# A change to a kernel

A Trainium2 kernel in Tile. Each change is traced through the code before it is run; then its result is given, and at the end why.

## The inputs

From the reference program:

~~~python
kernel_name = 'mk_seq_postln_d2_jaxref_r8_8b5587'
~~~

The reference program's inputs, by name, type and shape:

~~~text
L0_attn_x: float32 [16, 256, 128]
L0_attn_Wq: float32 [128, 128]
L0_attn_Wk: float32 [128, 128]
L0_attn_Wv: float32 [128, 128]
L0_attn_Eq: float32 [129, 8]
L0_attn_Ek: float32 [129, 8]
L0_attn_Ev: float32 [129, 8]
L0_ffn_Wqkv: float32 [6, 128, 3072]
L0_ffn_q_scale: float32 [6, 64]
L0_ffn_k_scale: float32 [6, 64]
L0_ffn_Wo: float32 [6, 1024, 128]
L0_ffn_ln_g: float32 [6, 128]
L0_ffn_ln_b: float32 [6, 128]
L0_ffn_W1: float32 [6, 128, 682]
L0_ffn_b1: float32 [6, 682]
L0_ffn_W2: float32 [6, 341, 128]
L0_ffn_b2: float32 [6, 128]
L1_attn_Wqkv: float32 [128, 384]
L1_attn_bqkv: float32 [384]
L1_attn_Wout: float32 [128, 128]
L1_attn_bout: float32 [128]
L1_ffn_gate_w: float32 [128, 8]
L1_ffn_w1: float32 [8, 128, 64]
L1_ffn_b1: float32 [8, 64]
L1_ffn_w2: float32 [8, 64, 128]
L1_ffn_b2: float32 [8, 128]
~~~

## The kernel

This version passes the check below. Parts that the changes do not touch are left out, as marked.

~~~python
import math
from contextlib import ExitStack
from types import SimpleNamespace
import numpy as np
import concourse.bass as bass
import concourse.tile as tile
from concourse import mybir
from concourse.masks import make_identity
from concourse._compat import with_exitstack
F32 = mybir.dt.float32
AF = mybir.ActivationFunctionType
ALU = mybir.AluOpType
AX = mybir.AxisListType
PSUM = bass.MemoryType.PSUM
DRAM = bass.MemoryType.DRAM
P = 128
NB, S, D = 16, 256, 128
NT = S // P
H, HD = 16, 8
# ... lines 20 to 26 stand in the diff
DI = 341
WIN = 32
QK_SCALE = 8.0
NE, EC = 8, 64
LN_EPS = 1e-5
NEG = -1e30
ENGINES = (
    mybir.EngineType.PE,
    mybir.EngineType.Activation,
    mybir.EngineType.DVE,
    mybir.EngineType.Pool,
)
def shape_constants():
    f = np.float32
    c = {}
    r = np.arange(NREL)[:, None]
# ... lines 43 to 60 stand in the diff
    t = np.arange(S, dtype=f)
    fr = t[:, None] * inv_freq[None, :]
    fr = np.concatenate([fr, fr], -1)
    base = ((half + f(0.4 * DH)) / f(1.4 * DH)).astype(f)
    power = (t - f(S // 2)) / f(WIN // 2)
    scale = np.power(base[None, :], power[:, None]).astype(f)
    scale = np.concatenate([scale, scale], -1)
    inv = (f(1.0) / scale).astype(f)
    sign = np.where(np.arange(DH) < DH // 2, f(-1), f(1))[None, :]
    cos, sin = np.cos(fr).astype(f), np.sin(fr).astype(f) * sign
    rot = np.stack([cos * scale, sin * scale, cos * inv, sin * inv])
    c["rot"] = np.ascontiguousarray(
        rot.reshape(4, NT, P, DH).transpose(2, 0, 1, 3).reshape(P, 4 * NT * DH)
    ).astype(f)
    i = np.arange(P)[:, None]
    j = np.arange(2 * WIN)[None, :]
    seen = (j >= i % WIN) & (j <= i % WIN + WIN)
    c["band1"] = np.where(seen, f(0), f(NEG))
    c["band0"] = np.where(seen & ((i >= WIN) | (j >= WIN)), f(0), f(NEG))
    c["hmask"] = np.tile(np.repeat(np.eye(4, dtype=f), HD, axis=0), (4, 1))
    causal = np.where(np.arange(S)[None, :] <= np.arange(S)[:, None], f(0), f(10000.0))
    c["causal"] = np.ascontiguousarray(
        causal.reshape(NT, P, S).transpose(1, 0, 2).reshape(P, NT * S)
    )
    es = np.zeros((NE, NE // 2, 2, EC), f)
    for e in range(NE):
        es[e, e // 2, e % 2, :] = 1
    c["esel"] = es.reshape(NE, (NE // 2) * 2 * EC)
    low = (np.arange(NE)[None, :] < np.arange(NE)[:, None]).astype(f)
    c["lower"] = np.ascontiguousarray(np.tile(low.reshape(1, -1), (P, 1)))
    return {k: np.ascontiguousarray(v, dtype=f) for k, v in c.items()}
def bcast(ap, shape):
    return ap.to_broadcast(list(shape))
@with_exitstack
def transformer_kernel(ctx: ExitStack, tc: tile.TileContext, I, out: bass.AP):
    nc = tc.nc
    V, A, G, T = nc.vector, nc.scalar, nc.gpsimd, nc.tensor
# ... lines 98 to 105 stand in the diff
        return p2.tile([P, 1024], F32, name="big")
    def small():
        return p1.tile([P, 512], F32, name="small")
    flip = [0]
    def evac(o, i):
        flip[0] += 1
        if flip[0] % 3:
            A.copy(o, i)
        else:
            V.tensor_copy(o, i)
    ident = const.tile([P, P], F32, name="ident")
    make_identity(nc, ident)
    mhalf = const.tile([P, 1], F32, name="mhalf")
    V.memset(mhalf, -0.5)
    xb = [xp.tile([P, NT, D], F32, name=f"xb{b}") for b in range(NB)]
    def inv_sqrt(o, i):
        G.tensor_tensor(o, i, bcast(mhalf, i.shape), ALU.pow)
    def layernorm(o, i):
        st = lnp.tile([P, 6], F32, name="ln_st")
        V.bn_stats(st, i)
        mv = lnp.tile([P, 2], F32, name="ln_mv")
        V.bn_aggr(mv, st)
        ve = lnp.tile([P, 1], F32, name="ln_ve")
        V.tensor_scalar_add(ve, mv[:, 1:2], LN_EPS)
        rs = lnp.tile([P, 1], F32, name="ln_rs")
        inv_sqrt(rs, ve)
        V.tensor_scalar(o, i, mv[:, 0:1], rs, ALU.subtract, ALU.mult)
    def load_weights(i, what):
        if what in "qkv":
            at = "qkv".index(what) * INNER
            t = wq.tile([P, INNER], F32, name=f"w_{what}")
# ... lines 137 to 150 left out
    def load_layer(i):
        return {what: load_weights(i, what) for what in ("q", "k", "v", "o", "w1", "w2")}
    def in_order(first):
        last = {}
        for ins in list(nc.cur_bb.bb.instructions)[first:]:
            if ins.engine not in ENGINES:
                continue
            if ins.engine in last:
                tc.add_manual_dep(
                    ins,
                    last[ins.engine].name,
                    mybir.DependencyInfo(
                        mybir.DependencyClass.NoSync, mybir.DependencyReason.DATA
                    ),
                    reason="order",
                )
            last[ins.engine] = ins
    env = SimpleNamespace(
        big=big,
        small=small,
        evac=evac,
        ident=ident,
        inv_sqrt=inv_sqrt,
        layernorm=layernorm,
        load_layer=load_layer,
# ... lines 176 to 182 stand in the diff
        causal_attention(tc, I, xa, xb, env)
        experts(tc, I, xa, out, env)
# ... lines 185 to 228 stand in the diff
                hi = su.tile([1, HD], F32, name=f"r_{n}hi")
                nc.sync.dma_start(lo, I[f"L0_attn_{n}"][0:P])
                nc.sync.dma_start(hi, I[f"L0_attn_{n}"][P:NREL])
                em[n] = (lo, hi)
            for n in ("c_asc", "c_desc"):
                lo = su.tile([P, NEXT], F32, name=f"r_{n}lo")
                hi = su.tile([1, NEXT], F32, name=f"r_{n}hi")
# ... lines 236 to 281 stand in the diff
            last = NEXT - first - NREL
# ... lines 283 to 505 stand in the diff
    big, small, evac, ident = env.big, env.small, env.evac, env.ident
    HF = DH // 2
    NP = H // 2
    with ExitStack() as octx:
        cst = octx.enter_context(tc.tile_pool(name="w_cst", bufs=1))
        rot = cst.tile([P, 4, NT, DH], F32, name="w_rot")
        nc.sync.dma_start(rot, I["rot"].rearrange("p (a t d) -> p a t d", a=4, t=NT))
# ... lines 513 to 517 left out
        for n in ("q", "k"):
            sc[n] = cst.tile([P, DEPTH, DH], F32, name=f"w_{n}s")
            nc.sync.dma_start(
                sc[n].rearrange("p i d -> p (i d)"),
                I[f"L0_ffn_{n}_scale"].rearrange("i d -> (i d)").partition_broadcast(P),
            )
        b2 = cst.tile([P, DEPTH, D], F32, name="w_b2")
        nc.sync.dma_start(
            b2.rearrange("p i d -> p (i d)"),
            I["L0_ffn_b2"].rearrange("i d -> (i d)").partition_broadcast(P),
# ... lines 528 to 531 left out
        with nc.allow_non_contiguous_dma(reason="small vectors, one element per partition"):
# ... lines 533 to 541 left out
        one = octx.enter_context(tc.tile_pool(name="a_one", bufs=1))
        two = octx.enter_context(tc.tile_pool(name="a_two", bufs=2))
        thr = octx.enter_context(tc.tile_pool(name="a_thr", bufs=3))
        fou = octx.enter_context(tc.tile_pool(name="a_fou", bufs=4))
        NTL = NB * NT
        N = DEPTH * NTL
        weights = [layer0] + [dict() for _ in range(DEPTH - 1)]
        tabs = [None] * DEPTH
        st = [dict() for _ in range(N)]
        xin, xs_of, kT_of, ffn = {}, {}, {}, {}
# ... lines 552 to 581 left out
        def tables(i):
            tabs[i] = {}
            for n, at in (("q", 0), ("k", 2)):
                s_ = sc[n][:, i, :]
# ... lines 586 to 599 left out
        def inputs(m):
            i, b, t = where(m)
            if t == 0:
# ... lines 603 to 605 left out
                xs = thr.tile([P, NT, P + DH], F32, name="a_xs")
# ... lines 607 to 617 left out
        def project(m, j):
# ... lines 619 to 646 left out
        def lengths(m):
            ss = two.tile([P, 2, H], F32, name="a_ss")
# ... lines 649 to 651 left out
        def normalise(m):
            ss = st[m]["ss"]
# ... lines 654 to 659 left out
        def project_v(m):
            i, b, t = where(m)
            xs = xs_of[i, b]
            va = thr.tile([P, 2, NP, DH], F32, name="a_va")
            vb = thr.tile([P, 2, NP, DH], F32, name="a_vb")
            wv = weights[i]["v"].rearrange("p (c e d) -> p c e d", c=NP, e=2)
# ... lines 666 to 688 left out
        def turn(m, j):
            i, b, t = where(m)
            if j == 0:
                dst = two.tile([P, NP, P], F32, name="a_qT")
# ... lines 693 to 733 left out
        def exponentials(m, h0, h1):
            s_ = st[m]
            for h in range(h0, h1):
                A.activation(
                    s_["pr"][:, h],
                    s_["pr"][:, h],
                    AF.Exp,
                    bias=s_["nb"][:, h : h + 1],
                    accum_out=s_["den"][:, h : h + 1],
                )
        def turn_weights(m):
            pT = two.tile([P, NP, P], F32, name="a_pT")
            pr = st[m]["pr"].rearrange("p (c s) k -> p c (s k)", c=NP)
            for c in range(2):
                ps = small().rearrange("p (c s) -> p c s", c=4)
                for k in range(4):
                    T.transpose(ps[:, k, :], pr[:, 4 * c + k, :], ident)
                A.copy(pT[:, 4 * c : 4 * c + 4], ps)
            st[m]["pT"] = pT
# ... lines 753 to 813 left out
        W = 2 * S
# ... lines 815 to 830 left out
            for k, x in enumerate(f["tiles"]):
# ... lines 832 to 912 left out
        first = len(nc.cur_bb.bb.instructions)
# ... lines 914 to 917 left out
        for at in range(N + 9):
# ... lines 919 to 922 left out
def causal_attention(tc, I, xa, xb, env):
    nc = tc.nc
    V, A, G, T = nc.vector, nc.scalar, nc.gpsimd, nc.tensor
    big, small, evac, ident = env.big, env.small, env.evac, env.ident
    layernorm = env.layernorm
    scale = 1.0 / math.sqrt(HD)
    NU = 8
    with ExitStack() as ctx:
        cst = ctx.enter_context(tc.tile_pool(name="c_cst", bufs=1))
        two = ctx.enter_context(tc.tile_pool(name="c_two", bufs=2))
# ... lines 933 to 939 left out
        hmask = cst.tile([P, 4], F32, name="c_hmask")
# ... lines 941 to 945 left out
        bias = cst.tile([P, 2], F32, name="c_bias")
# ... lines 947 to 949 left out
        spread = [cst.tile([P, NT, H, 32], F32, name=f"c_spread{k}") for k in range(3)]
        for v in spread:
            G.memset(v, 0.0)
        st = {}
# ... lines 954 to 957 left out
        def norm(b):
            for t in range(NT):
                layernorm(xb[b][:, t, :], st[b]["y"][:, t, :])
        def turn(b):
            ps = small()
            for t in range(NT):
                T.transpose(ps[:, t * P : (t + 1) * P], xb[b][:, t, :], ident)
            xT = two.tile([P, S], F32, name="c_xT")
            A.copy(xT, ps[:, 0:S])
            st[b]["xT"] = xT
# ... lines 968 to 1006 left out
        def heads(u):
            lc, ap, x = u // 4, u // 2 % 2, u % 2
            return lc, [8 * ap + 4 * k + 2 * x + j for k in range(2) for j in range(2)]
# ... lines 1010 to 1040 left out
        def exponentials(b, u):
            lc, hs = heads(u)
            lg, nb = st[b, u, "lg"]
            for j, h in enumerate(hs):
                A.activation(
                    lg[:, j],
                    lg[:, j],
                    AF.Exp,
                    bias=nb[:, j : j + 1],
                    scale=-1.0,
                    accum_out=st[b, lc]["den"][:, h : h + 1],
                )
        def turn_weights(b, u):
            lc, hs = heads(u)
            lg, _ = st.pop((b, u, "lg"))
            pT = st[b, lc]["pT"]
            for mc in range(NT):
                ps = small().rearrange("p (k j s) -> p k j s", k=2, j=2)
                for j in range(4):
                    T.transpose(ps[:, j // 2, j % 2], lg[:, j, mc * P : (mc + 1) * P], ident)
                h0, x0 = hs[0] // 8 * 8, hs[0] % 4
                o = pT[:, mc, h0 : h0 + 8, :].rearrange("p (k j) s -> p k j s", k=2)
                o = o[:, :, x0 : x0 + 2]
                if mc == 0:
                    A.copy(o, ps)
                else:
                    V.tensor_copy(o, ps)
# ... lines 1068 to 1092 left out
            V.tensor_mul(oT, s_["po"][:, 0:P], rT)
# ... lines 1094 to 1104 left out
        AHEAD = {0: join, 1: norm, 3: turn, 4: project, 5: project_v}
        first = len(nc.cur_bb.bb.instructions)
        for step in AHEAD.values():
            step(0)
        N = NB * NU
        for at in range(N + 9):
# ... lines 1111 to 1126 left out
    V, A, G, T = nc.vector, nc.scalar, nc.gpsimd, nc.tensor
    big, small, evac, ident = env.big, env.small, env.evac, env.ident
    layernorm = env.layernorm
# ... lines 1130 to 1135 left out
        two = ctx.enter_context(tc.tile_pool(name="e_two", bufs=2))
        thr = ctx.enter_context(tc.tile_pool(name="e_thr", bufs=3))
# ... lines 1138 to 1251 left out
    arrays, args = {}, {}
    for name, a in given.items():
        arrays[f"in_{name}_dram"] = a
        args[name] = nc.dram_tensor(
            f"in_{name}_dram", a.shape, mybir.dt.from_np(a.dtype), kind="ExternalInput"
        ).ap()
    shape, dtype = _OUT
# ... lines 1259 to 1265 left out
~~~

## The check

Each version is built for the chip and then run in the instruction-level simulator with its race detector on. The run must end, and the outputs must be finite and agree with the reference within bounds. A version can fail by a data race, a semaphore race, a deadlock, NaN or inf, wrong values, a read of memory that it has not written, or a refusal by the build. The simulator fills memory that was never written with NaN and refuses most reads of bytes that still belong to an earlier tile. Tile gives a tile its slot at its first write; tiles of one tag take their slots in the order in which the code first writes them, while other ready work may be reordered; a deadlock over slots is found when the kernel is built.

## Change 1, to the kernel above

~~~diff
--- before.py
+++ after.py
@@ -20,7 +20,7 @@
 MAXD = 64
 NREL = 2 * MAXD + 1
 NEXT = 2 * S - 1
-NTAB = 2 * S - 16
+NTAB = 2 * P - 4
 DEPTH = 6
 DH = 64
 INNER = H * DH
@@ -43,18 +43,16 @@
     u = np.clip(np.arange(NEXT) - (S - 1), -MAXD, MAXD)[None, :] + MAXD
     c["c_asc"] = (r == u).astype(f)
     c["c_desc"] = np.ascontiguousarray(c["c_asc"][:, ::-1])
-    sel = np.zeros((HD, 16, 16, HD), f)
+    sel = np.zeros((HD, 4, 4, 4, HD), f)
     for d in range(HD):
-        for g in range(16):
-            sel[d, g, g, d] = 1
-    c["sel"] = sel.reshape(HD, 16 * P)
-    ss = np.zeros((16, HD, 8, P), f)
-    for j in range(16):
-        for g in range(8):
-            ss[j, :, g, 16 * g + j] = 1
-    c["sumsel"] = ss.reshape(P, 8 * P)
-    c["seld"] = np.tile(np.eye(HD, dtype=f), (16, 1))
-    c["dmask"] = np.repeat(np.eye(16, dtype=f), HD, axis=0)
+        for g in range(4):
+            sel[d, g, :, g, d] = 1
+    c["sel"] = sel.reshape(HD, 4 * P)
+    pick = np.zeros((4, 4, HD, 4, 4, HD), f)
+    for d in range(HD):
+        for g in range(4):
+            pick[:, :, d, g, g, d] = 1
+    c["pick"] = pick.reshape(P, P)
     c["anti"] = np.ascontiguousarray(np.eye(P, dtype=f)[::-1])
     half = np.arange(0, DH, 2, dtype=f)
     inv_freq = (f(1.0) / np.power(f(10000.0), half / f(DH))).astype(f)
@@ -98,8 +96,6 @@
     const = ctx.enter_context(tc.tile_pool(name="const", bufs=1))
     xp = ctx.enter_context(tc.tile_pool(name="xp", bufs=1))
     lnp = ctx.enter_context(tc.tile_pool(name="lnp", bufs=4))
-    wp = ctx.enter_context(tc.tile_pool(name="wp", bufs=2))
-    wq = ctx.enter_context(tc.tile_pool(name="wq", bufs=1))
     p2 = ctx.enter_context(tc.tile_pool(name="p2", bufs=2, space=PSUM))
     p1 = ctx.enter_context(tc.tile_pool(name="p1", bufs=4, space=PSUM))
     def big():
@@ -176,7 +172,10 @@
         load_weights=load_weights,
         in_order=in_order,
     )
-    layer0 = relative_attention(tc, I, xb, env)
+    relative_attention(tc, I, xb, env)
+    wp = ctx.enter_context(tc.tile_pool(name="wp", bufs=2))
+    wq = ctx.enter_context(tc.tile_pool(name="wq", bufs=1))
+    layer0 = load_layer(0)
     with tc.tile_pool(name="xap", bufs=1) as xap:
         xa = [xap.tile([P, NT, D], F32, name=f"xa{b}") for b in range(NB)]
         local_layers(tc, I, xa, xb, layer0, env)
@@ -185,44 +184,49 @@
 def relative_attention(tc, I, xb, env):
     nc = tc.nc
     V, A, G, T = nc.vector, nc.scalar, nc.gpsimd, nc.tensor
-    big, small, evac, ident = env.big, env.small, env.evac, env.ident
+    big, small, ident = env.big, env.small, env.ident
     layernorm = env.layernorm
     scale = 1.0 / HD**0.5
+    NU = 8
+    C0 = P - 4
+    E0 = MAXD - 4
     with ExitStack() as ctx:
         tab = ctx.enter_context(tc.tile_pool(name="r_tab", bufs=1))
-        xin = ctx.enter_context(tc.tile_pool(name="r_xin", bufs=2))
+        xin = ctx.enter_context(tc.tile_pool(name="r_xin", bufs=3))
         def load_x(b):
             t = xin.tile([P, NT, D], F32, name="r_x")
             nc.sync.dma_start(t, I["L0_attn_x"][b].rearrange("(t p) f -> p t f", p=P))
             return t
-        x_next = load_x(0)
-        wv = tab.tile([P, D], F32, name="r_wv")
-        nc.sync.dma_start(wv, I["L0_attn_Wv"])
-        dmask = tab.tile([P, 16], F32, name="r_dmask")
-        nc.sync.dma_start(dmask, I["dmask"])
-        seld = tab.tile([P, HD], F32, name="r_seld")
-        nc.sync.dma_start(seld, I["seld"])
-        wrep, wpad = {}, {}
+        xs = {0: load_x(0), 1: load_x(1)}
+        w = {}
+        for n in "qkv":
+            w[n] = tab.tile([P, D], F32, name=f"r_w{n}")
+            nc.sync.dma_start(w[n], I[f"L0_attn_W{n}"])
+        mask4 = tab.tile([P, 4], F32, name="r_mask4")
+        nc.sync.dma_start(mask4, I["hmask"])
+        pick = tab.tile([P, 4, 32], F32, name="r_pick")
+        nc.sync.dma_start(pick, I["pick"].rearrange("p (g m) -> p g m", g=4))
+        wrep = {}
+        for n in "qk":
+            wrep[n] = tab.tile([P, H, 4, HD], F32, name=f"r_wrep{n}")
+            G.tensor_copy(
+                wrep[n],
+                bcast(w[n].rearrange("p (h d) -> p h d", h=H).unsqueeze(2), (P, H, 4, HD)),
+            )
         tq = tab.tile([P, NTAB], F32, name="r_tq")
         tk = tab.tile([P, NTAB], F32, name="r_tk")
-        pp = tab.tile([P, NT, S], F32, name="r_pp")
-        tv = tab.tile([P, 384, HD], F32, name="r_tv")
+        tqc = [tab.tile([P, P - 4], F32, name=f"r_tqc{k}") for k in range(2)]
+        tkc = [tab.tile([P, P - 4], F32, name=f"r_tkc{k}") for k in range(2)]
+        eqb = tab.tile([P, 2], F32, name="r_eqb")
+        ekb = tab.tile([P, 2], F32, name="r_ekb")
+        pp = tab.tile([P, P], F32, name="r_pp")
+        ppc = tab.tile([P, MAXD], F32, name="r_ppc")
+        tv = tab.tile([P, P, HD], F32, name="r_tv")
+        tvc = tab.tile([P, MAXD, HD], F32, name="r_tvc")
+        evs = tab.tile([P, NT, HD], F32, name="r_evs")
         with tc.tile_pool(name="r_setup", bufs=1) as su, tc.tile_pool(
             name="r_dram", bufs=1, space=DRAM
         ) as dr:
-            for n, src in (("q", "L0_attn_Wq"), ("k", "L0_attn_Wk")):
-                w = su.tile([P, D], F32, name=f"r_w{n}")
-                nc.sync.dma_start(w, I[src])
-                wrep[n] = tab.tile([P, H, 16, HD], F32, name=f"r_wrep{n}")
-                V.tensor_copy(
-                    wrep[n],
-                    bcast(w.rearrange("p (h d) -> p h d", h=H).unsqueeze(2), (P, H, 16, HD)),
-                )
-                wpad[n] = tab.tile([P, 4, 4, 32], F32, name=f"r_wpad{n}")
-                G.memset(wpad[n], 0.0)
-                G.tensor_copy(
-                    wpad[n][:, :, :, 0:HD], w.rearrange("p (a g d) -> p g a d", a=4, g=4)
-                )
             em, cc = {}, {}
             for n in ("Eq", "Ek"):
                 lo = su.tile([P, HD], F32, name=f"r_{n}lo")
@@ -236,46 +240,52 @@
                 nc.sync.dma_start(lo, I[n][0:P])
                 nc.sync.dma_start(hi, I[n][P:NREL])
                 cc[n] = (lo, hi)
-            sel = su.tile([HD, 16, P], F32, name="r_sel")
-            nc.sync.dma_start(sel, I["sel"].rearrange("d (g m) -> d g m", g=16))
-            sumsel = su.tile([P, 8, P], F32, name="r_sumsel")
-            nc.sync.dma_start(sumsel, I["sumsel"].rearrange("p (g m) -> p g m", g=8))
-            tkq = su.tile([P, NTAB], F32, name="r_tkq")
-            def toeplitz(dst, n, c):
+            sel = su.tile([HD, 4, P], F32, name="r_sel")
+            nc.sync.dma_start(sel, I["sel"].rearrange("d (g m) -> d g m", g=4))
+            ones = su.tile([HD, 1], F32, name="r_ones")
+            V.memset(ones, 1.0)
+            anti = su.tile([P, P], F32, name="r_anti")
+            nc.sync.dma_start(anti, I["anti"])
+            def extended(n, c):
                 ps = small()
                 T.matmul(ps[0:HD, 0:NEXT], lhsT=em[n][0], rhs=cc[c][0], start=True, stop=False)
                 T.matmul(ps[0:HD, 0:NEXT], lhsT=em[n][1], rhs=cc[c][1], start=False, stop=True)
                 ext = su.tile([HD, NEXT], F32, name=f"r_ext{n}{c}")
                 V.tensor_copy(ext, ps[0:HD, 0:NEXT])
+                return ext
+            def toeplitz(dst, ext):
                 ps = small()
-                for j in range(16):
+                for j in range(4):
+                    o = S - 1 - C0 - j
                     T.matmul(
                         ps[:, 0:NTAB],
                         lhsT=sel[:, j, :],
-                        rhs=ext[:, 15 - j : 15 - j + NTAB],
+                        rhs=ext[:, o : o + NTAB],
                         start=(j == 0),
-                        stop=(j == 15),
+                        stop=(j == 3),
                     )
-                V.tensor_copy(dst, ps[:, 0:NTAB])
-            toeplitz(tq, "Eq", "c_asc")
-            toeplitz(tkq, "Ek", "c_asc")
-            toeplitz(tk, "Ek", "c_desc")
-            prod = su.tile([P, NTAB], F32, name="r_prod")
-            V.tensor_mul(prod, tq, tkq)
-            for mc in range(NT):
-                ps = small()
-                for g in range(8):
-                    o = 240 - P * mc - 16 * g
-                    T.matmul(
-                        ps[:, 0:S],
-                        lhsT=sumsel[:, g, :],
-                        rhs=prod[:, o : o + S],
-                        start=(g == 0),
-                        stop=(g == 7),
-                    )
-                V.tensor_copy(pp[:, mc, :], ps[:, 0:S])
-            anti = su.tile([P, P], F32, name="r_anti")
-            nc.sync.dma_start(anti, I["anti"])
+                V.tensor_scalar_mul(dst, ps[:, 0:NTAB], -scale)
+                return ps
+            extq, extk = extended("Eq", "c_asc"), extended("Ek", "c_asc")
+            ps = toeplitz(tq, extq)
+            V.tensor_copy(eqb[:, 0:1], ps[:, 0:1])
+            V.tensor_copy(eqb[:, 1:2], ps[:, NTAB - 1 : NTAB])
+            toeplitz(tk, extended("Ek", "c_desc"))
+            V.tensor_copy(ekb[:, 0:1], tk[:, 0:1])
+            V.tensor_copy(ekb[:, 1:2], tk[:, NTAB - 1 : NTAB])
+            for k in range(2):
+                q0, k0 = (0, P) if k == 0 else (P, 0)
+                qe, ke = (0, NTAB - 1) if k == 0 else (NTAB - 1, 0)
+                V.tensor_scalar_sub(tqc[k], tq[:, q0 : q0 + P - 4], tq[:, qe : qe + 1])
+                V.tensor_scalar_sub(tkc[k], tk[:, k0 : k0 + P - 4], tk[:, ke : ke + 1])
+            prod = su.tile([HD, NEXT], F32, name="r_prod")
+            V.tensor_mul(prod, extq, extk)
+            ps = small()
+            T.matmul(ps[0:1, 0:NEXT], lhsT=ones, rhs=prod, start=True, stop=True)
+            frow = su.tile([1, NEXT], F32, name="r_frow")
+            V.tensor_scalar_mul(frow, ps[0:1, 0:NEXT], -scale)
+            fx = dr.tile([1, NEXT], F32, name="r_fx")
+            nc.sync.dma_start(fx, frow)
             ev = I["L0_attn_Ev"]
             evx = dr.tile([NEXT, HD], F32, name="r_evx")
             first = S - 1 - MAXD
@@ -283,223 +293,424 @@
             nc.sync.dma_start(evx[0:first], bcast(ev[0:1], (first, HD)))
             nc.sync.dma_start(evx[first : first + NREL], ev)
             nc.sync.dma_start(evx[first + NREL : NEXT], bcast(ev[NREL - 1 : NREL], (last, HD)))
-            win = su.tile([P, 384 * HD], F32, name="r_win")
-            nc.sync.dma_start(
-                win, bass.AP(evx.tensor, evx.offset, [[HD, P], [1, 384 * HD]])
-            )
-            tvf = tv.rearrange("p s d -> p (s d)")
-            for i in range(384 * HD // 512):
-                ps = small()
-                T.matmul(
-                    ps, lhsT=anti, rhs=win[:, i * 512 : (i + 1) * 512], start=True, stop=True
-                )
-                V.tensor_copy(tvf[:, i * 512 : (i + 1) * 512], ps)
+            def windows(n, src, d, width, parts):
+                t = su.tile([P, width], F32, name=f"r_win{n}")
+                for p0, p1, o in parts:
+                    nc.sync.dma_start(
+                        t[p0:p1],
+                        bass.AP(
+                            src.tensor, src.offset + d * (o + p0), [[d, p1 - p0], [1, width]]
+                        ),
+                    )
+                return t
+            whole = ((0, P, P),)
+            corner = ((0, MAXD, 2 * P), (MAXD, P, MAXD))
+            fe = su.tile([P, 1], F32, name="r_fe")
+            ee = su.tile([P, HD], F32, name="r_ee")
+            for k in range(2):
+                rows, e = slice(MAXD * k, MAXD * k + MAXD), (NREL - 1) * k
+                u = (NEXT - 1) * k
+                nc.sync.dma_start(fe[rows], fx[0:1, u : u + 1].rearrange("a b -> (a b)").partition_broadcast(MAXD))
+                nc.sync.dma_start(ee[rows], ev[e].partition_broadcast(MAXD))
+                nc.sync.dma_start(evs[:, 1 - k], ev[e].partition_broadcast(P))
+            for dst, n, src, d, width, parts, end in (
+                (tv.rearrange("p s d -> p (s d)"), "v", evx, HD, P * HD, whole, None),
+                (tvc.rearrange("p s d -> p (s d)"), "vc", evx, HD, MAXD * HD, corner, ee),
+                (pp, "p", fx, 1, P, whole, None),
+                (ppc, "pc", fx, 1, MAXD, corner, fe),
+            ):
+                win = windows(n, src, d, width, parts)
+                for i in range(0, width, 512):
+                    n_ = min(512, width - i)
+                    ps = small()
+                    T.matmul(
+                        ps[:, 0:n_], lhsT=anti, rhs=win[:, i : i + n_], start=True, stop=True
+                    )
+                    if end is None:
+                        V.tensor_copy(dst[:, i : i + n_], ps[:, 0:n_])
+                    else:
+                        V.tensor_sub(
+                            dst[:, i : i + n_].rearrange("p (s d) -> p s d", d=d),
+                            ps[:, 0:n_].rearrange("p (s d) -> p s d", d=d),
+                            bcast(end.unsqueeze(1), (P, n_ // d, d)),
+                        )
         one = ctx.enter_context(tc.tile_pool(name="r_one", bufs=1))
         two = ctx.enter_context(tc.tile_pool(name="r_two", bufs=2))
-        layer0 = None
-        for b in range(NB):
-            x = x_next
-            if b + 1 < NB:
-                x_next = load_x(b + 1)
-            if b == 1:
-                layer0 = env.load_layer(0)
+        thr = ctx.enter_context(tc.tile_pool(name="r_thr", bufs=3))
+        spread = [one.tile([P, 2, NT, H, 32], F32, name=f"r_spread{k}") for k in range(2)]
+        rqs = [one.tile([P, H, NT, 2, P], F32, name=f"r_rq{k}") for k in range(2)]
+        for k in range(2):
+            G.memset(spread[k], 0.0)
+            G.memset(rqs[k], 0.0)
+        st = {b: {} for b in range(NB)}
+        def turn(b):
             ps = small()
             for t in range(NT):
-                T.transpose(ps[:, t * P : (t + 1) * P], x[:, t, :], ident)
+                T.transpose(ps[:, t * P : (t + 1) * P], xs[b][:, t, :], ident)
             xT = two.tile([P, S], F32, name="r_xT")
-            V.tensor_copy(xT, ps[:, 0:S])
-            qk = {}
-            for n in ("q", "k"):
-                ps = big().rearrange("p (g s) -> p g s", g=4)
-                for g in range(4):
-                    T.matmul(
-                        ps[:, g, :],
-                        lhsT=wpad[n][:, g].rearrange("p a d -> p (a d)"),
-                        rhs=xT,
-                        start=True,
-                        stop=True,
-                    )
-                qk[n] = one.tile([P, 4, S], F32, name=f"r_{n}P")
-                A.copy(qk[n], ps)
+            A.copy(xT, ps[:, 0:S])
+            st[b]["xT"] = xT
+        def project(b):
+            ps = small()
+            for j, n in enumerate("qk"):
+                T.matmul(
+                    ps[:, j * S : (j + 1) * S], lhsT=w[n], rhs=st[b]["xT"], start=True, stop=True
+                )
+            q = two.tile([P, S], F32, name="r_q")
+            A.copy(q, ps[:, 0:S])
+            k = two.tile([P, S], F32, name="r_k")
+            A.mul(k, ps[:, S : 2 * S], -scale)
+            qe = two.tile([P, S], F32, name="r_qe")
+            for t in range(NT):
+                L = slice(t * P, (t + 1) * P)
+                G.tensor_scalar(qe[:, L], q[:, L], eqb[:, t : t + 1], None, ALU.add)
+            st[b].update(q=q, k=k, qe=qe)
+        def spread_k(b, lc):
+            ks = one.tile([P, 4, 2, P], F32, name=f"r_ks{lc}")
+            k, mc = st[b]["k"], 1 - lc
+            m4 = bcast(mask4.unsqueeze(2), (P, 4, P))
+            G.tensor_mul(ks[:, :, 0], bcast(k[:, lc * P : (lc + 1) * P].unsqueeze(1), (P, 4, P)), m4)
+            ke = two.tile([P, P], F32, name="r_ke")
+            G.tensor_scalar(ke, k[:, mc * P : (mc + 1) * P], ekb[:, mc : mc + 1], None, ALU.add)
+            G.tensor_mul(ks[:, :, 1], bcast(ke.unsqueeze(1), (P, 4, P)), m4)
+            st[b]["ks", lc] = ks
+        def project_v(b):
             ps = small()
             for t in range(NT):
                 T.matmul(
                     ps[:, t * P : (t + 1) * P],
-                    lhsT=xT[:, t * P : (t + 1) * P],
-                    rhs=wv,
+                    lhsT=st[b]["xT"][:, t * P : (t + 1) * P],
+                    rhs=w["v"],
                     start=True,
                     stop=True,
                 )
-            v = one.tile([P, NT, D], F32, name="r_v")
-            A.copy(v.rearrange("p t f -> p (t f)"), ps[:, 0 : NT * D])
-            kd = one.tile([P, H, S], F32, name="r_kd")
-            for h0 in range(0, H, 4):
-                ps = big()
-                for h in range(4):
+            v = spread[b % 2]
+            for t in range(NT):
+                i = ps[:, t * P : (t + 1) * P].rearrange("p (a q d) -> p a q d", a=4, q=4)
+                for kind in range(2):
+                    o = v[:, kind, t]
+                    o = bass.AP(o.tensor, o.offset, [list(o.ap[0]), [128, 4], [40, 4], [1, HD]])
+                    if kind == 0:
+                        V.tensor_copy(o, i)
+                    else:
+                        e = evs[:, t].unsqueeze(1).unsqueeze(1)
+                        V.tensor_add(o, i, bcast(e, (P, 4, 4, HD)))
+            st[b]["v"] = v
+        def diagonal(b, n):
+            ps = big()
+            xr = st[b]["xT"].rearrange("p (u r i) -> p u r i", r=4, i=16)
+            for h in range(H):
+                for r in range(4):
                     T.matmul(
-                        ps[:, h * S : (h + 1) * S],
-                        lhsT=wrep["k"][:, h0 + h].rearrange("p j d -> p (j d)"),
-                        rhs=xT,
+                        ps[32 * r : 32 * r + 32, 64 * h : 64 * h + 64],
+                        lhsT=wrep[n][:, h].rearrange("p j d -> p (j d)"),
+                        rhs=xr[:, :, r, :],
                         start=True,
                         stop=True,
                     )
-                V.tensor_mul(
-                    kd[:, h0 : h0 + 4, :].rearrange("p h (g j) -> p (h g) j", j=16),
-                    ps.rearrange("p (a j) -> p a j", j=16),
-                    bcast(dmask.unsqueeze(1), (P, 64, 16)),
-                )
-            for lc in range(NT):
-                L = slice(lc * P, (lc + 1) * P)
-                qd = one.tile([P, H, P], F32, name="r_qd")
-                for h0 in range(0, H, 8):
-                    ps = big()
-                    for h in range(8):
-                        T.matmul(
-                            ps[:, h * P : (h + 1) * P],
-                            lhsT=wrep["q"][:, h0 + h].rearrange("p j d -> p (j d)"),
-                            rhs=xT[:, L],
-                            start=True,
-                            stop=True,
-                        )
-                    V.tensor_mul(
-                        qd[:, h0 : h0 + 8, :].rearrange("p h (g j) -> p (h g) j", j=16),
-                        ps.rearrange("p (a j) -> p a j", j=16),
-                        bcast(dmask.unsqueeze(1), (P, 64, 16)),
+            d = one.tile([P, H, NT, 2, 4, 4], F32, name="r_d")
+            V.tensor_mul(
+                d.rearrange("p h t s g i -> p (h t s g) i"),
+                ps.rearrange("p (a i) -> p a i", i=4),
+                bcast(mask4.unsqueeze(1), (P, 256, 4)),
+            )
+            st[b]["d", n] = d
+        def chunk(table, d, c):
+            ps = big()
+            for g in range(4):
+                for x in range(2):
+                    at = 8 * c + 4 * x + g
+                    r, s_ = at // 4 % 4, at // 16
+                    o = C0 - 4 * at
+                    rows = slice(32 * r, 32 * r + 32)
+                    T.matmul(
+                        ps[:, 512 * x + 128 * g : 512 * x + 128 * g + 128],
+                        lhsT=table[rows, o : o + P],
+                        rhs=d[rows].rearrange("p h t s g i -> p (h t) s g i")[:, :, s_, g, :],
+                        start=True,
+                        stop=True,
                     )
-                rk = one.tile([P, NT, H, P], F32, name="r_rk")
-                for mc in range(NT):
-                    for g0 in range(0, 8, 4):
-                        ps = big().rearrange("p (g h j) -> p g h j", g=4, h=H)
-                        for g in range(4):
-                            lg = 8 * lc + g0 + g
-                            o = P * mc - 16 * lg + 240
+            return ps
+        def corners(ps, tables, d, halves, upper, phase):
+            for g in range(4):
+                for r in range(4):
+                    k = (r + phase) % 2
+                    t, s_ = halves[k]
+                    at = 4 * r + g
+                    rows = slice(32 * r, 32 * r + 32)
+                    o0 = 64 * (k ^ upper)
+                    T.matmul(
+                        ps[o0 : o0 + 64, 64 * at : 64 * at + 64],
+                        lhsT=tables[k][rows, E0 - 4 * at : E0 - 4 * at + 64],
+                        rhs=d[rows, :, t, s_, g, :],
+                        start=True,
+                        stop=True,
+                    )
+        def rq_chunk(b, c):
+            ps = chunk(tq, st[b]["d", "k"], c)
+            o = rqs[b % 2].rearrange("p h t k m -> p (h t) k m")[:, :, 0, 32 * c : 32 * c + 32]
+            A.copy(
+                o.rearrange("p a (g i) -> p g a i", i=4),
+                ps.rearrange("p (g a i) -> p g a i", g=8, i=4),
+            )
+        def rq_corners(b, phase):
+            if phase == 0:
+                st[b]["rqc"] = big()
+            ps = st[b]["rqc"]
+            corners(ps, tqc, st[b]["d", "k"], ((1, 0), (0, 1)), 1, phase)
+            if phase == 1:
+                for t in range(NT):
+                    rows = slice(MAXD * (1 - t), MAXD * (1 - t) + MAXD)
+                    o = rqs[b % 2][rows, :, t, 1, MAXD * t : MAXD * t + MAXD]
+                    A.copy(
+                        o.rearrange("p h (g i) -> p g h i", i=4),
+                        ps[rows].rearrange("p (g h i) -> p g h i", g=16, i=4),
+                    )
+        def rk_chunk(b, c):
+            if c == 0:
+                st[b]["rk"] = one.tile([P, H, NT, P], F32, name="r_rk")
+            ps = chunk(tk, st[b]["d", "q"], c)
+            o = st[b]["rk"].rearrange("p h t l -> p (h t) l")[:, :, 32 * c : 32 * c + 32]
+            V.tensor_add(
+                o.rearrange("p a (g i) -> p g a i", i=4),
+                ps.rearrange("p (g a i) -> p g a i", g=8, i=4),
+                bcast(
+                    pp[:, 32 * c : 32 * c + 32].rearrange("p (g i) -> p g i", i=4).unsqueeze(2),
+                    (P, 8, 2 * H, 4),
+                ),
+            )
+        def rk_corners(b, phase):
+            if phase == 0:
+                st[b]["rkc_ps"] = big()
+            ps = st[b]["rkc_ps"]
+            corners(ps, tkc, st[b]["d", "q"], ((0, 1), (1, 0)), 0, phase)
+            if phase == 1:
+                rkc = one.tile([P, H, MAXD], F32, name="r_rkc")
+                V.tensor_add(
+                    rkc.rearrange("p h (g i) -> p g h i", i=4),
+                    ps.rearrange("p (g h i) -> p g h i", g=16, i=4),
+                    bcast(
+                        ppc.rearrange("p (g i) -> p g i", i=4).unsqueeze(2), (P, 16, H, 4)
+                    ),
+                )
+                st[b]["rkc"] = rkc
+        def heads(u):
+            lc, ap, x = u // 4, u // 2 % 2, u % 2
+            return lc, [8 * ap + 4 * k + 2 * x + j for k in range(2) for j in range(2)]
+        def weights(b, u):
+            lc, hs = heads(u)
+            s_ = st[b]
+            if u % 4 == 0:
+                den = two.tile([P, H], F32, name="r_den")
+                pT = two.tile([P, 2, H, P], F32, name="r_pT")
+                st[b, lc] = {"den": den, "pT": pT}
+            L = slice(lc * P, (lc + 1) * P)
+            ps = big().rearrange("p (k j o s) -> p k j o s", k=2, j=2, o=2)
+            def content(o):
+                for k in range(2):
+                    a, x = hs[2 * k] // 4, hs[2 * k] % 4
+                    r = slice(32 * a, 32 * a + 32)
+                    T.matmul(
+                        ps[:, k, :, o],
+                        lhsT=s_["qe" if o else "q"][r, L],
+                        rhs=s_["ks", lc][r, x : x + 2, o, :],
+                        start=(o == 1),
+                        stop=(o == 0),
+                    )
+            content(1)
+            for j, h in enumerate(hs):
+                T.matmul(
+                    ps[:, j // 2, j % 2, 0],
+                    lhsT=s_["rk"][:, h, lc, :],
+                    rhs=ident,
+                    is_transpose=True,
+                    start=False,
+                    stop=False,
+                )
+            l0, m0 = MAXD * (1 - lc), MAXD * lc
+            m = slice(m0, m0 + MAXD)
+            for j, h in enumerate(hs):
+                T.matmul(
+                    ps[l0 : l0 + MAXD, j // 2, j % 2, 1, m],
+                    lhsT=s_["rkc"][m, h, :],
+                    rhs=ident[m, m],
+                    start=False,
+                    stop=False,
+                )
+            content(0)
+            lg = thr.tile([P, 4, S], F32, name="r_lg")
+            nb = thr.tile([P, 4], F32, name="r_nb")
+            for j, h in enumerate(hs):
+                V.tensor_tensor_reduce(
+                    lg[:, j],
+                    ps[:, j // 2, j % 2].rearrange("p o s -> p (o s)"),
+                    rqs[b % 2][:, h, lc].rearrange("p o s -> p (o s)"),
+                    1.0,
+                    3e38,
+                    ALU.add,
+                    ALU.min,
+                    nb[:, j : j + 1],
+                )
+            st[b, u, "lg"] = lg, nb
+        def exponentials(b, u):
+            lc, hs = heads(u)
+            lg, nb = st[b, u, "lg"]
+            for j, h in enumerate(hs):
+                A.activation(
+                    lg[:, j],
+                    lg[:, j],
+                    AF.Exp,
+                    bias=nb[:, j : j + 1],
+                    scale=-1.0,
+                    accum_out=st[b, lc]["den"][:, h : h + 1],
+                )
+        def turn_weights(b, u):
+            lc, hs = heads(u)
+            lg, _ = st.pop((b, u, "lg"))
+            pT = st[b, lc]["pT"]
+            h0, x0 = hs[0] // 8 * 8, hs[0] % 4
+            for o in range(2):
+                ps = small().rearrange("p (k j s) -> p k j s", k=2, j=2)
+                for j in range(4):
+                    T.transpose(ps[:, j // 2, j % 2], lg[:, j, o * P : (o + 1) * P], ident)
+                to = pT[:, o, h0 : h0 + 8, :].rearrange("p (k j) s -> p k j s", k=2)
+                to = to[:, :, x0 : x0 + 2]
+                if o == 0 or u % 2:
+                    A.copy(to, ps)
+                else:
+                    V.tensor_copy(to, ps)
+        def positions(b, lc):
+            s_ = st[b, lc]
+            ps = small()
+            for g in range(8):
+                for r in range(4):
+                    l = 32 * r + 4 * g
+                    T.matmul(
+                        ps[32 * r : 32 * r + 32, 64 * g : 64 * g + 64],
+                        lhsT=tv[:, l : l + 4].rearrange("p i d -> p (i d)"),
+                        rhs=s_["pT"][:, 0, :, l : l + 4],
+                        start=(g == 0),
+                        stop=False,
+                    )
+            m = slice(MAXD * lc, MAXD * lc + MAXD)
+            for g in range(8):
+                for r in range(2):
+                    l = 32 * r + 4 * g
+                    r_ = r + 2 * (1 - lc)
+                    lr = l + MAXD * (1 - lc)
+                    T.matmul(
+                        ps[32 * r_ : 32 * r_ + 32, 64 * g : 64 * g + 64],
+                        lhsT=tvc[m, l : l + 4].rearrange("p i d -> p (i d)"),
+                        rhs=s_["pT"][m, 1, :, lr : lr + 4],
+                        start=False,
+                        stop=(g == 7),
+                    )
+            z = two.tile([P, 8, H, 4], F32, name="r_z")
+            V.tensor_mul(
+                z.rearrange("p g h i -> p (g h) i"),
+                ps.rearrange("p (a i) -> p a i", i=4),
+                bcast(mask4.unsqueeze(1), (P, P, 4)),
+            )
+            s_["z"] = z
+        def values(b, lc):
+            s_ = st[b, lc]
+            po = small()
+            for q in range(4):
+                for o in range(2):
+                    for a in range(4):
+                        h = 4 * a + q
+                        for r in range(4):
                             T.matmul(
-                                ps[:, g],
-                                lhsT=tk[:, o : o + P],
-                                rhs=qd[:, :, 16 * (g0 + g) : 16 * (g0 + g + 1)],
-                                start=True,
-                                stop=True,
+                                po[32 * r : 32 * r + 32, 32 * a : 32 * a + 32],
+                                lhsT=st[b]["v"][:, o, lc ^ o, h, :],
+                                rhs=s_["pT"][:, o, h, 32 * r : 32 * r + 32],
+                                start=(q == 0 and o == 0 and a == 0),
+                                stop=False,
                             )
-                        ls = lc * P + 16 * g0
-                        V.tensor_add(
-                            rk[:, mc, :, 16 * g0 : 16 * g0 + 64].rearrange(
-                                "p h (g j) -> p g h j", j=16
-                            ),
-                            ps,
-                            bcast(
-                                pp[:, mc, ls : ls + 64]
-                                .rearrange("p (g j) -> p g j", j=16)
-                                .unsqueeze(2),
-                                (P, 4, H, 16),
-                            ),
-                        )
-                rq = one.tile([P, H, S], F32, name="r_rq")
-                for g0 in range(0, 16, 4):
-                    ps = big().rearrange("p (g h j) -> p g h j", g=4, h=H)
-                    for g in range(4):
-                        o = P * lc - 16 * (g0 + g) + 240
-                        T.matmul(
-                            ps[:, g],
-                            lhsT=tq[:, o : o + P],
-                            rhs=kd[:, :, 16 * (g0 + g) : 16 * (g0 + g + 1)],
-                            start=True,
-                            stop=True,
-                        )
-                    A.copy(
-                        rq[:, :, 16 * g0 : 16 * g0 + 64].rearrange("p h (g j) -> p g h j", j=16),
-                        ps,
+            for q in range(4):
+                for r in range(4):
+                    rows = slice(32 * r, 32 * r + 32)
+                    T.matmul(
+                        po[rows, 0:P],
+                        lhsT=pick[rows, q, :],
+                        rhs=s_["z"][rows].rearrange("p g (a q) i -> p q a g i", q=4)[:, q],
+                        start=False,
+                        stop=(q == 3),
                     )
-                pT = one.tile([P, NT, H, P], F32, name="r_pT")
-                den = two.tile([P, H], F32, name="r_den")
-                def logits(a):
-                    hs = slice(4 * a, 4 * a + 4)
-                    ps = big().rearrange("p (g s) -> p g s", g=4)
-                    for g in range(4):
-                        T.matmul(
-                            ps[:, g, :],
-                            lhsT=qk["q"][32 * a : 32 * a + HD, g, L],
-                            rhs=qk["k"][32 * a : 32 * a + HD, g, :],
-                            start=True,
-                            stop=True,
-                        )
-                    lg = two.tile([P, 4, S], F32, name="r_lg")
-                    V.tensor_add(lg, ps, rq[:, hs, :])
-                    ps = big().rearrange("p (g s) -> p g s", g=4)
-                    for g in range(4):
-                        for mc in range(NT):
-                            T.transpose(
-                                ps[:, g, mc * P : (mc + 1) * P], rk[:, mc, 4 * a + g, :], ident
-                            )
-                    V.tensor_add(lg, ps, lg)
-                    mx = two.tile([P, 4], F32, name="r_mx")
-                    V.tensor_reduce(mx, lg, AX.X, ALU.max, negate=True)
-                    nb = two.tile([P, 4], F32, name="r_nb")
-                    V.tensor_scalar_mul(nb, mx, scale)
-                    pr = two.tile([P, 4, S], F32, name="r_pr")
-                    for g in range(4):
-                        A.activation(
-                            pr[:, g, :],
-                            lg[:, g, :],
-                            AF.Exp,
-                            bias=nb[:, g : g + 1],
-                            scale=scale,
-                            accum_out=den[:, 4 * a + g : 4 * a + g + 1],
-                        )
-                    return pr
-                prs = {}
-                for a in range(5):
-                    if a < 4:
-                        prs[a] = logits(a)
-                    if a:
-                        for mc in range(NT):
-                            ps = small().rearrange("p (g s) -> p g s", g=4)
-                            for g in range(4):
-                                T.transpose(
-                                    ps[:, g, :], prs[a - 1][:, g, mc * P : (mc + 1) * P], ident
-                                )
-                            A.copy(pT[:, mc, 4 * a - 4 : 4 * a, :], ps)
-                z = one.tile([P, H, P], F32, name="r_z")
-                for g0 in range(0, 8, 4):
-                    ps = big().rearrange("p (g h j) -> p g h j", g=4, h=H)
-                    for g in range(4):
-                        for mc in range(NT):
-                            s0 = 16 * (8 * lc + g0 + g) - P * mc + P
-                            T.matmul(
-                                ps[:, g],
-                                lhsT=tv[:, s0 : s0 + 16, :].rearrange("p s d -> p (s d)"),
-                                rhs=pT[:, mc, :, 16 * (g0 + g) : 16 * (g0 + g + 1)],
-                                start=(mc == 0),
-                                stop=(mc == NT - 1),
-                            )
-                    V.tensor_mul(
-                        z[:, :, 16 * g0 : 16 * g0 + 64].rearrange("p h (g j) -> p g h j", j=16),
-                        ps,
-                        bcast(dmask.unsqueeze(1).unsqueeze(1), (P, 4, H, 16)),
-                    )
-                ps = small()
-                for h in range(H):
-                    o = ps[:, h * HD : (h + 1) * HD]
-                    for mc in range(NT):
-                        T.matmul(
-                            o,
-                            lhsT=pT[:, mc, h, :],
-                            rhs=v[:, mc, h * HD : (h + 1) * HD],
-                            start=(mc == 0),
-                            stop=False,
-                        )
-                    T.matmul(o, lhsT=z[:, h, :], rhs=seld, start=False, stop=True)
-                rd = two.tile([P, H], F32, name="r_rd")
-                V.reciprocal(rd, den)
-                y = two.tile([P, H, HD], F32, name="r_y")
-                V.tensor_mul(
-                    y,
-                    ps[:, 0:D].rearrange("p (h d) -> p h d", h=H),
-                    bcast(rd.unsqueeze(2), (P, H, HD)),
-                )
-                yf = y.rearrange("p h d -> p (h d)")
-                V.tensor_add(yf, yf, x[:, lc, :])
-                layernorm(xb[b][:, lc, :], yf)
-        return layer0
+            y = two.tile([P, H, HD], F32, name="r_y")
+            V.transpose(y.rearrange("p h d -> p (h d)"), po[:, 0:P])
+            rd = two.tile([P, H], F32, name="r_rd")
+            V.reciprocal(rd, s_["den"])
+            G.tensor_mul(y, y, bcast(rd.unsqueeze(2), (P, H, HD)))
+            yf = y.rearrange("p h d -> p (h d)")
+            G.tensor_add(yf, yf, xs[b][:, lc, :])
+            s_["y"] = yf
+        def norm(b, lc):
+            layernorm(xb[b][:, lc, :], st.pop((b, lc))["y"])
+        AHEAD = {
+            1: [(project,)],
+            2: [(diagonal, "k")],
+            3: [(project_v,), (spread_k, 0)],
+            4: [(rq_chunk, 0)],
+            5: [(rq_chunk, 1), (rq_chunk, 2)],
+            6: [(rq_chunk, 3)],
+            7: [(diagonal, "q")],
+        }
+        BEHIND = {2: positions, 3: values, 4: norm}
+        first = len(nc.cur_bb.bb.instructions)
+        N = NB * NU
+        turn(0)
+        for u in AHEAD:
+            if u == 6:
+                rq_corners(0, 0)
+            for step, *args in AHEAD[u]:
+                step(0, *args)
+            if u == 7:
+                rq_corners(0, 1)
+        for at in range(N + 5):
+            b, u = divmod(at, NU)
+            live = b < NB
+            if u == 0:
+                if b:
+                    exponentials(b - 1, 7)
+                if live:
+                    rk_chunk(b, 0)
+                    rk_chunk(b, 1)
+                if b:
+                    values(b - 1, 0)
+                if live:
+                    rk_chunk(b, 2)
+                    rk_chunk(b, 3)
+                    rk_corners(b, 0)
+                if b:
+                    turn_weights(b - 1, 6)
+                if b + 1 < NB:
+                    turn(b + 1)
+                if live:
+                    rk_corners(b, 1)
+                    spread_k(b, 1)
+                if b:
+                    norm(b - 1, 0)
+            if live:
+                weights(b, u)
+            if u == 6 and b + 1 < NB:
+                rq_corners(b + 1, 0)
+            if u and 0 <= at - 2 < N:
+                turn_weights(*divmod(at - 2, NU))
+            if u and at - 1 < N:
+                exponentials(*divmod(at - 1, NU))
+            if u == 6 and b + 1 < NB:
+                rq_corners(b + 1, 1)
+            if u in BEHIND and b:
+                BEHIND[u](b - 1, 1)
+            if u == 4 and b + 2 < NB:
+                xs[b + 2] = load_x(b + 2)
+            if u == 7 and live:
+                positions(b, 0)
+            if b + 1 < NB:
+                for step, *args in AHEAD.get(u, ()):
+                    step(b + 1, *args)
+        env.in_order(first)
 def local_layers(tc, I, xa, xb, layer0, env):
     nc = tc.nc
     V, A, G, T = nc.vector, nc.scalar, nc.gpsimd, nc.tensor
~~~

### Trace

1. The diff, hunk by hunk.
   - `NTAB` goes from 496 to 252.
   - `sel` is reshaped to [8,4·128]. `pick` is new. `sumsel`, `seld` and `dmask` go.
   - `wp`/`wq` are opened later, and `layer0 = load_layer(0)` follows `relative_attention`.
   - Setup has new tables `tqc`, `tkc`, `eqb`, `ekb`, `ppc`, `tvc`, `evs`, a DRAM row `r_fx`, and windows flipped through `anti`.
   - The per-batch loop becomes a pipeline over `at`, with tags in `one`, `two`, `thr`, PSUM from `big` (2 slots of 2 banks) and `small` (4 banks), closed by `env.in_order(first)`.

2. Do the late `wp`/`wq` break `load_weights`? It reads `wq` as a closure name. The first call is now `load_layer(0)`, after both assignments, and the new `relative_attention` does not call it. This closes.

3. SBUF in bytes, with 32-byte padding.
   - `const` 544, `xp` 16384, `lnp` 512.
   - `tab`: 1536+32+512+4096+2048+2048+64+512+256+4096+2048+64 = 17312. `xin` 3072.
   - `one`: spread 16384, rq 65536, ks 8192, d 4096, rk 16384, rkc 4096 = 114688.
   - `two`: 2×(4·1024+512+64+16384+2048+512+64) = 47360. `thr`: 3×4128 = 12384.
   - The sum is 212256, against about 208 KiB. It fits, with a few hundred bytes to spare. The setup pool is closed before `one` opens and is smaller.

4. Table indices. `toeplitz` reads `ext` from 131−j to 382−j, inside 511. `chunk` reads `o = 124−4·at`: at=0 gives 124..251, at=31 gives 0..127, inside 252. Corners read 60−4·at plus 64 columns: at=0 ends at 124, which is the width of `tqc`. Column c of `tq` is relative position 255+l−m in `ext`. For query chunk 0 and key chunk 1, l=64+l' gives 60−4·at+l', and `tqc[0]` starts at 0. For the other block the start is 128, matching `q0 = P`. These agree.

5. Is the scale consistent? `k`, `tq`, `tk` and `frow` carry −scale. `eqb` is copied from unscaled `ps`, and `qe` multiplies scaled `ke`, so that product carries −scale once. The off-diagonal block is (q+Eq_end)(k+Ek_end) plus the corner differences; `ppc` subtracts `fe`. `ALU.min` then `scale=-1.0, bias=nb` yields exp(logit − max). Corner windows: row p=0 takes window row 127 at o=64, index 191+i; l−m for query 64+i and key 128 is also 191+i. Row 64 gives 383−64+i, correct for chunk 1.

6. PSUM bits in `weights`. View (k j o s) puts k in its own bank. `content(1)` has start=True and clears the bank, setting only o=1 columns. The `is_transpose` matmuls then find o=0 clear and overwrite; `rkc` adds onto o=1; `content(0)` adds onto o=0. Overwriting is what the transpose must do there, so it does not matter whether an fp32 transpose adds. The stop flag missing on o=1 has no effect on the chip, since the Trainium skill's PSUM page says `last_mm` behaves as 0x0.

7. `values`: start occurs at q=o=a=0 for each r, clearing quadrant r; later a find clear bits and overwrite; all 128 columns are filled. Spread column 128a+40q+d is head 4a+q at offset 8q, so row 8q+d of each block is the head's. `V.transpose` of 32×32 blocks gives y[l, 8h+d]. The pick matmul reads z columns (a,g,i), l'=4g+i. `positions` starts each quadrant at g=0, and the off part adds at quadrants r+2 for lc=0. The indices and the start flags agree.

8. Can two row tiles meet in one bank × quadrant? `chunk`: r=(2c+x)%4 is fixed per bank x. `corners`: r=0 and 1 share a bank, but `k=(r+phase)%2` sends them to different 64-row halves; phase 1 comes after full-height matmuls. `pick` pairs row r with quadrant r. The Trainium skill's PSUM page measures the fault for row tiles of one tiling mode in one bank × quadrant. In `weights`, `rkc` (64 rows, 0–63 at lc=0) is followed by `content(0)` at rows 64–127 for ap=1, and both touch bank 1, quadrants 2–3. The tiling modes differ (64 rows against 32), and the skill does not say whether those overlap. This stays a residual doubt.

9. Preamble: `diagonal(0,"q")` takes the single `r_d` slot while `rq_corners(0,1)`, issued afterwards, still reads the old tile. Is that a cycle? The vector multiply waits for the release, hence for the corner matmuls. Those need `tqc`, the old d and `rqc`, and follow on TensorE only the diagonal's matmuls, whose `big` slot comes from `rq_chunk(0,3)`, freed by ScalarE. Nothing there waits on the multiply. No cycle.

10. Steady slots. `r_lg` has 3 buffers; `weights(at)` precedes `turn_weights(at-2)` except at u=0, so at, at−1, at−2 are exactly three. `r_pT` (b,0) is first written at u=2, after `values(b-1,0)` at u=0; (b,1) at u=6, after `values(b-1,1)` at u=3. `project_v(b+1)` reuses `spread[(b-1)%2]` after `values(b-1,1)` in the same u=3. `load_x(b+2)` at u=4 follows that reader too. `rqc` holds one `big` through phase 1, and only `small` tiles intervene in the loop. The tail: at=N+1 turns (15,7), N+2..N+4 finish it. All close.

11. Operands. GpSimd takes only SBUF (`q`, `k`, `ke`, `y`). VectorE takes one PSUM input in `tensor_tensor_reduce`, `tensor_add` and `tensor_sub`. Unwritten bytes: `rqs` and `spread` are zeroed; corners fill both halves over the two phases; `rk` gets all four chunks before `weights`. Closed.

12. Weighing: no certain fault was found. The riskiest new accesses are the `rkc` and `content(0)` matmuls in one bank, where the written-bit order closes the values and only the unlike row tiles leave doubt. The `r_d` wait closes by the absence of a path back from the corner matmuls. The forecast is a pass, with a bank conflict as the chief alternative.

Verdict before the run: it passes the check (chance of passing: 77 in 100).

### Result

The version failed with a data race.

~~~text
PsumBankConflict: PSUM bank conflict (core 0): PE WRITE(big_533) and the earlier PE WRITE(big_533) both use PSUM bank 2, partitions 64-95, and nothing orders them: the earlier instruction is PE instruction #264 and engine PE is only synchronized with PE instructions through #242. PSUM collision: two Tensor Engine matmuls from different row tiles (stationary operands at SBUF partitions 32 and 0, tiling mode 32x64) write the same PSUM bank quadrant (partitions 64-127 and 64-127) without ordering. The PE array runs different row tiles of one tiling mode concurrently; on trn2 this is NRT error 1004 (PSUM_COLLISION) at 4 or more fp32 columns per matmul and silently wrong sums at 1-2 columns.
Prior Instruction I-547 :  PE Matmult out=[dt.float32@big_533_set+65984:[[1024, 64], [1, 64]]] in=[dt.float32@r_d_472_set+32812:[[1024, 32], [64, 16], [1, 4]], dt.float32@r_tkc1_122_set+4000:[[124, 32], [1, 64]]] start_tensor_calc=True stop_tensor_calc=True tile_size=(32, 64) tile_position=(32, 64) 
Current Instruction I-555 :  PE Matmult out=[dt.float32@big_533_set+65536:[[1024, 64], [1, 64]]] in=[dt.float32@r_d_472_set+32:[[1024, 32], [64, 16], [1, 4]], dt.float32@r_tkc1_122_set+60:[[124, 32], [1, 64]]] start_tensor_calc=True stop_tensor_calc=True tile_size=(32, 64) tile_position=(0, 64) 
~~~

## Why change 1 failed

Another version passed the same check. Against the failing version (the hunks that bear on the fault; one other is left out):

~~~diff
--- before.py
+++ after.py
@@ -396,15 +396,23 @@
                         e = evs[:, t].unsqueeze(1).unsqueeze(1)
                         V.tensor_add(o, i, bcast(e, (P, 4, 4, HD)))
             st[b]["v"] = v
+        def rows_of(s_, r):
+            return r if s_ else r ^ 2
         def diagonal(b, n):
             ps = big()
-            xr = st[b]["xT"].rearrange("p (u r i) -> p u r i", r=4, i=16)
+            xT = st[b]["xT"]
             for h in range(H):
                 for r in range(4):
+                    c0, c1 = rows_of(0, r), rows_of(1, r)
+                    xr = bass.AP(
+                        xT.tensor,
+                        xT.offset + 16 * c0,
+                        [list(xT.ap[0]), [P, NT], [MAXD + 16 * (c1 - c0), 2], [1, 16]],
+                    )
                     T.matmul(
                         ps[32 * r : 32 * r + 32, 64 * h : 64 * h + 64],
                         lhsT=wrep[n][:, h].rearrange("p j d -> p (j d)"),
-                        rhs=xr[:, :, r, :],
+                        rhs=xr,
                         start=True,
                         stop=True,
                     )
@@ -420,7 +428,8 @@
             for g in range(4):
                 for x in range(2):
                     at = 8 * c + 4 * x + g
-                    r, s_ = at // 4 % 4, at // 16
+                    s_ = at // 16
+                    r = rows_of(s_, at // 4 % 4)
                     o = C0 - 4 * at
                     rows = slice(32 * r, 32 * r + 32)
                     T.matmul(
@@ -431,21 +440,26 @@
                         stop=True,
                     )
             return ps
-        def corners(ps, tables, d, halves, upper, phase):
+        def corners(tables, d, halves, upper, phase):
+            ps = big()
             for g in range(4):
-                for r in range(4):
-                    k = (r + phase) % 2
-                    t, s_ = halves[k]
-                    at = 4 * r + g
-                    rows = slice(32 * r, 32 * r + 32)
-                    o0 = 64 * (k ^ upper)
-                    T.matmul(
-                        ps[o0 : o0 + 64, 64 * at : 64 * at + 64],
-                        lhsT=tables[k][rows, E0 - 4 * at : E0 - 4 * at + 64],
-                        rhs=d[rows, :, t, s_, g, :],
-                        start=True,
-                        stop=True,
-                    )
+                for x in range(2):
+                    at = 8 * phase + 4 * x + g
+                    for k in range(2):
+                        t, s_ = halves[k]
+                        r = rows_of(s_, at // 4)
+                        rows = slice(32 * r, 32 * r + 32)
+                        o0 = 64 * (k ^ upper)
+                        T.matmul(
+                            ps[o0 : o0 + 64, 512 * x + 64 * g : 512 * x + 64 * g + 64],
+                            lhsT=tables[k][rows, E0 - 4 * at : E0 - 4 * at + 64],
+                            rhs=d[rows, :, t, s_, g, :],
+                            start=True,
+                            stop=True,
+                        )
+            return ps.rearrange("p (x c) -> p x c", x=2)[:, :, 0:256].rearrange(
+                "p x (g h i) -> p x g h i", g=4, i=4
+            )
         def rq_chunk(b, c):
             ps = chunk(tq, st[b]["d", "k"], c)
             o = rqs[b % 2].rearrange("p h t k m -> p (h t) k m")[:, :, 0, 32 * c : 32 * c + 32]
@@ -454,18 +468,16 @@
                 ps.rearrange("p (g a i) -> p g a i", g=8, i=4),
             )
         def rq_corners(b, phase):
-            if phase == 0:
-                st[b]["rqc"] = big()
-            ps = st[b]["rqc"]
-            corners(ps, tqc, st[b]["d", "k"], ((1, 0), (0, 1)), 1, phase)
-            if phase == 1:
-                for t in range(NT):
-                    rows = slice(MAXD * (1 - t), MAXD * (1 - t) + MAXD)
-                    o = rqs[b % 2][rows, :, t, 1, MAXD * t : MAXD * t + MAXD]
-                    A.copy(
-                        o.rearrange("p h (g i) -> p g h i", i=4),
-                        ps[rows].rearrange("p (g h i) -> p g h i", g=16, i=4),
-                    )
+            ps = corners(tqc, st[b]["d", "k"], ((1, 0), (0, 1)), 1, phase)
+            for t in range(NT):
+                rows = slice(MAXD * (1 - t), MAXD * (1 - t) + MAXD)
+                m0 = MAXD * t + 32 * phase
+                A.copy(
+                    rqs[b % 2][rows, :, t, 1, m0 : m0 + 32].rearrange(
+                        "p h (x g i) -> p x g h i", x=2, i=4
+                    ),
+                    ps[rows],
+                )
         def rk_chunk(b, c):
             if c == 0:
                 st[b]["rk"] = one.tile([P, H, NT, P], F32, name="r_rk")
@@ -480,20 +492,16 @@
                 ),
             )
         def rk_corners(b, phase):
+            ps = corners(tkc, st[b]["d", "q"], ((0, 1), (1, 0)), 0, phase)
             if phase == 0:
-                st[b]["rkc_ps"] = big()
-            ps = st[b]["rkc_ps"]
-            corners(ps, tkc, st[b]["d", "q"], ((0, 1), (1, 0)), 0, phase)
-            if phase == 1:
-                rkc = one.tile([P, H, MAXD], F32, name="r_rkc")
-                V.tensor_add(
-                    rkc.rearrange("p h (g i) -> p g h i", i=4),
-                    ps.rearrange("p (g h i) -> p g h i", g=16, i=4),
-                    bcast(
-                        ppc.rearrange("p (g i) -> p g i", i=4).unsqueeze(2), (P, 16, H, 4)
-                    ),
-                )
-                st[b]["rkc"] = rkc
+                st[b]["rkc"] = one.tile([P, H, MAXD], F32, name="r_rkc")
+            m = slice(32 * phase, 32 * phase + 32)
+            pc = ppc[:, m].rearrange("p (x g i) -> p x g i", x=2, i=4).unsqueeze(3)
+            V.tensor_add(
+                st[b]["rkc"][:, :, m].rearrange("p h (x g i) -> p x g h i", x=2, i=4),
+                ps,
+                bcast(pc, (P, 2, 4, H, 4)),
+            )
         def heads(u):
             lc, ap, x = u // 4, u // 2 % 2, u % 2
             return lc, [8 * ap + 4 * k + 2 * x + j for k in range(2) for j in range(2)]
~~~

The rule comes from the message: two matmuls of one tiling mode from different row tiles must not write one PSUM bank and quadrant without ordering. The Trainium skill's PSUM page measures that collision.

`corners` places column group `64 * at` with `at = 4 * r + g`, so r=0 and r=1 share the tile's first bank. Half `64 * (k ^ upper)` uses `k = (r + phase) % 2`. For `tkc` with `upper` 0, phase 0 gives r=1 k=1, and phase 1 gives r=0 k=1: both write partitions 64–127 of that bank. I-547's offset 65984 is 64·1024+448, so at=7 and r=1. I-555's 65536 is at=0, r=0. The tile is held across `rk_corners(b, 0)` and `rk_corners(b, 1)`; PE is synchronized only through #242, before #264.

In the repair each phase takes its own `big()`. Bank x gets `at = 8 * phase + 4 * x + g`, and `rows_of` gives the two halves rows r and r^2. Each bank half then has one row tile, and a reused slot waits for its evacuation. That is a cure; `diagonal` and `chunk` move the data to match.

The measured chip fault concerns overlapping streams. The code puts `turn`, `turn_weights` or both between the phases, so chip harm is unclear (not run).

The trace in hindsight. Step 8 went wrong. It saw that `corners` puts r=0 and r=1 in one bank, then closed with "phase 1 comes after full-height matmuls". That assumed intervening matmuls order the two phases; queue order alone is not completion. The printed calls showed the gap: between `rk_corners(b, 0)` and `rk_corners(b, 1)` stand only `turn_weights`, skipped when b is 0, and `turn`, skipped in the last batch. Neither reads the held tile, and nothing makes PE wait for phase 0. Listing (r, k) for both phases gives the collision.

In the first `rq_corners` pair, `diagonal` takes a `big` slot between the phases, which likely makes PE wait for an evacuation; the message names only the `tkc` pair.

Step 8's remaining doubt, `rkc` against `content(0)`, is not touched by the printed hunks of the repair. If the hunk left out does not touch it either, it passed the check, which says nothing about the chip. The SBUF total of 212256 recounts correctly.

To carry over. When small matmuls of one tiling mode fill a PSUM tile in phases, list row tile, bank and quadrant across all phases, and accept an order between two row tiles only from a real wait or an explicit drain, not from matmuls issued in between.
